# A change to a kernel

A Trainium2 kernel in raw Bass. Each change is traced through the code before it is run; then its result is given, and at the end why.

## The inputs

The reference program's inputs, by name, type and shape:

~~~text
x: float32 [16, 256, 256]
ctx_1024: float32 [16, 120, 256]
mask_Bx1xSxS2_ik1: int32 [16, 1, 256, 120]
L0_attn_pos_emb: float32 [2048, 256]
L0_attn_global_memory: float32 [1, 64, 256]
L0_attn_conv_w: float32 [256, 256, 4]
L0_attn_conv_b: float32 [256]
L0_attn_gate_w: float32 [512, 256]
L0_attn_gate_b: float32 [256]
L0_attn_out_w: float32 [256, 256]
L0_attn_out_b: float32 [256]
L0_xattn_Wq: float32 [256, 256]
L0_xattn_Wk: float32 [256, 256]
L0_xattn_Wv: float32 [256, 256]
L0_xattn_Wo: float32 [256, 256]
L0_ffn_router_w: float32 [8, 256]
L0_ffn_w1: float32 [8, 512, 256]
L0_ffn_w2: float32 [8, 256, 512]
L0_ffn_w3: float32 [8, 512, 256]
~~~

## The kernel

This version passes the check below. Parts that the changes do not touch are left out, as marked.

~~~python
from contextlib import ExitStack
import numpy as np
import concourse.bass as bass
from concourse import mybir
F32 = mybir.dt.float32
BF16 = mybir.dt.bfloat16
I32 = mybir.dt.int32
U32 = mybir.dt.uint32
ALU = mybir.AluOpType
ACT = mybir.ActivationFunctionType
AX_X = mybir.AxisListType.X
P = 128
D = 256
DT = D // P
H = 16
HD = D // H
HU = H // DT
NB = 16
S = 256
# ... lines 20 to 23 left out
KX = 120
E = 8
# ... lines 26 to 40 left out
SLOTS = len(Q_PARTS)
KS = SLOTS * HD
KX_ROWS = KS + HU
class Memory:
    def __init__(self, nc, a, ctx):
# ... lines 46 to 48 left out
        self.neg_ident = self.sb("neg_ident", [P, P], BF16)
        self.eps = self.sb("eps", [P, 4])
        self.scores = [self.ps(f"ps_scores{i}", [P, HU, P]) for i in range(2)]
        self.turn = self.ps("ps_turn", [P, HU, P])
        self.half = [self.turn[:, 4 * g:4 * g + 4, :] for g in range(2)]
# ... lines 54 to 57 left out
        self.q_stack, self.k_stack = (self.sb(n, [k, H * 2 * S], BF16) for n, k in (("q_stack", KX_ROWS), ("k_stack", KS)))
        self.wq, self.wo = (self.taps[:, :, t, :] for t in range(2))
        self.mask, self.zero = (
            [self.taps[:, i, t, 0:NT * KX].bitcast(I32).rearrange("p (n k) -> p n k", n=NT) for i in range(2)]
            for t in (2, 3))
        self.qs = [self.q_stack[0:KS, i * H * S:(i + 1) * H * S].rearrange("k (h t) -> k h t", h=H) for i in range(2)]
        self.ks = [self.k_stack[:, i * H * 2 * KX:(i + 1) * H * 2 * KX].rearrange("k (h r t) -> k h r t", h=H, r=2)
# ... lines 65 to 68 left out
        self.q_scr = [nc.dram_tensor(f"q_scr{i}", [3, D, S], BF16, kind="Internal").ap() for i in range(2)]
        self.k_scr = nc.dram_tensor("k_scr", [3, D, NB, KX], BF16, kind="Internal").ap()
        self.v_scr = nc.dram_tensor("v_scr", [NB, KX, H * 2 * HD], F32, kind="Internal").ap()
    def sb(self, name, shape, dt=F32, ctx=None):
        return (ctx or self.ctx).enter_context(self.nc.sbuf_tensor(name, shape, dt))
# ... lines 74 to 77 left out
def build(nc, a):
    with ExitStack() as ctx:
# ... lines 80 to 82 left out
        m.table = nc.dram_tensor("table", [N_TAB * P, 2], F32, kind="Internal").ap()
        m.xn_rows = nc.dram_tensor("xn_rows", [TOKENS + P, D], F32, kind="Internal").ap()
# ... lines 85 to 87 left out
def self_attention(m, ctx):
    nc, a = m.nc, m.a
    sb = lambda n, s, dt=F32: m.sb(n, s, dt, ctx)
    sem = lambda n: m.sem("sa_" + n)
    UPR = 2 * DT * NT
    OPR = UPR // 2
    R = 2
    NP = NB // R
# ... lines 96 to 104 left out
    wT = sb("wT", [P, DT, R, S])
    wp = sb("wp", [P, 3, DT, R, S], BF16)
    rest = sb("rest", [P, DT, S])
    gn = sb("gn", [P, D])
    gT = sb("gT", [P, DT, GK])
    gp = sb("gp", [P, 3, DT, GK], BF16)
    grest = sb("grest", [P, DT, GK])
    qs, ks = ([first[:].rearrange("k (h r t) -> k h r t", h=H, r=R), sb(n, [k, H, R, S], BF16)[:]]
              for first, n, k in ((m.q_stack, "qs1", KX_ROWS), (m.k_stack, "ks1", KS)))
    gs = [sb(f"gs{i}", [KX_ROWS, H, GK], BF16) for i in range(2)]
    vl = [sb(f"vl{i}", [P, NT, H, 2 * HD]) for i in range(2)]
    vg = [sb(f"vg{i}", [P, H, 2 * HD]) for i in range(2)]
    stats = [sb(f"stats{i}", [P, NT, 6]) for i in range(2)]
    mv = [sb(f"mv{i}", [P, NT, 2]) for i in range(2)]
    rstd = [sb(f"rstd{i}", [P, NT, 1]) for i in range(2)]
    rec = [sb(f"rec{i}", [P, H, 1]) for i in range(2)]
    att = [[sb(f"att{n}{kind}", [P, D]) for kind in range(2)] for n in range(NT)]
    memory = att[1][1]
    attT = sb("attT", [P, 2 * DT, S])
    tanhT = sb("tanhT", [P, DT, S])
# ... lines 125 to 138 stand in the diff
    x_first, first_in, conv_in, rest_in = sem("x_first"), sem("first_in"), sem("conv_in"), sem("rest_in")
    x_in = [sem("x_in0"), sem("x_in1")]
    pool_set, dve_set, bias_set = sem("pool_set"), sem("dve_set"), sem("bias_set")
    stepped, mv_done, rstd_done, norm_done, w_done = (
        sem(n) for n in ("stepped", "mv_done", "rstd_done", "norm_done", "w_done"))
    wT_made, wT_read, w_first, w_split = (sem(n) for n in ("wT_made", "wT_read", "w_first", "w_split"))
    row0_stored, w_stored = sem("row0_stored"), sem("w_stored")
    row0_stacked, w_stacked, g_stacked = (
        [sem(f"{n}{i}") for i in range(3)] for n in ("row0_stacked", "w_stacked", "g_stacked"))
    vl_done, xb_done, vg_done = sem("vl_done"), sem("xb_done"), sem("vg_done")
    mem_made, mem_read, conv_made, conv_read, gT_made, gT_read = (
        sem(n) for n in ("mem_made", "mem_read", "conv_made", "conv_read", "gT_made", "gT_read"))
    g_first, g_split, g_stored = (sem(n) for n in ("g_first", "g_split", "g_stored"))
    scored, maxed, shifted, exped, valued, out_copied = (
        sem(n) for n in ("scored", "maxed", "shifted", "exped", "valued", "out_copied"))
    max_turned, max_copied = sem("max_turned"), sem("max_copied")
    back_made, back_read, att_made, att_read = (
        sem(n) for n in ("back_made", "back_read", "att_made", "att_read"))
    gate_made, diff_done, tanh_done, half_done, mixed, proj_made, proj_read = (
        sem(n) for n in ("gate_made", "diff_done", "tanh_done", "half_done", "mixed", "proj_made", "proj_read"))
    ctx_in = [sem("ctx_in0"), sem("ctx_in1")]
    cT_made, cT_read, kv_made, k_read, k_first, v_read, k_split, k_stored = (
        sem(n) for n in ("cT_made", "cT_read", "kv_made", "k_read", "k_first", "v_read", "k_split", "k_stored"))
    v_stored = [sem("v_stored0"), sem("v_stored1")]
    N_FIRST, N_CONV, N_REST = 2 * 16, 4 * 16, 7 * 16
    side = [m.half[i].rearrange("p a b -> p (a b)") for i in range(2)]
    def unit(s):
        return s // 4, s % 2, s // 2 % 2
    def global_unit(b, s):
        return UPR // 2 * b + s // 2
    def sync_program(sp):
# ... lines 170 to 175 left out
        def stack(dst, scratch, parts, loaded, before, under_way, paced=True):
            for s, part in enumerate(parts):
                if paced and (s > 2 or under_way):
                    sp.wait_ge(loaded[s % 3], before + 16 * (s // 3))
                sp.dma_start(dst[s:KS:SLOTS], scratch[part].rearrange("(h d) t -> d h t", d=HD))\
                    .then_inc(loaded[s % 3], 16)
        def stack_first_pair(r, stored, stacked, paced):
            rows = w_scr[0][:, :, r * S:(r + 1) * S]
            sp.wait_ge(w_split, 3 * r + 3)
# ... lines 185 to 188 left out
        def stack_w(p):
            i = p % 2
            sp.wait_ge(w_split, 3 * R * (p + 1))
# ... lines 192 to 196 left out
            if p > 1:
                sp.wait_ge(shifted, R * UPR * (p - 1))
            stack(qs[i].rearrange("k h r t -> k h (r t)"), w_scr[i], Q_PARTS, w_stacked, 64 * p, False)
            stack(ks[i].rearrange("k h r t -> k h (r t)"), w_scr[i], K_PARTS, w_stacked, 64 * p + 32, True)
        def stack_g(p):
# ... lines 202 to 208 left out
            if p > 1:
                sp.wait_ge(shifted, R * UPR * (p - 1))
# ... lines 211 to 215 left out
        def store_keys_values(c):
            sp.wait_ge(k_split, 3 * c + 3)
# ... lines 218 to 228 left out
        def stack_cross_keys():
            sp.wait_ge(k_stored, 16 * R)
            sp.wait_ge(shifted, R * UPR * (NP - 1))
            for s, part in enumerate(K_PARTS):
                if s > 2:
                    sp.wait_ge(m.k_stacked[s % 3], 16)
                sp.dma_start(m.ks[0][s:KS:SLOTS].rearrange("k h r t -> k h (r t)"),
                             m.k_scr[part, :, 0:R, :].rearrange("(h d) r t -> d h (r t)", d=HD))\
                    .then_inc(m.k_stacked[s % 3], 16)
        def stack_cross_queries(r):
            sp.wait_ge(w_split, 3 * (NB + r) + 3)
# ... lines 240 to 269 left out
        for i in range(3):
            sp.wait_ge(m.k_stacked[i], 32)
            sp.wait_ge(m.q_stacked[i], 32 * R)
        sp.wait_ge(k_stored, 16 * NB)
        for stored in v_stored:
            sp.wait_ge(stored, 16 * NB // 2)
    def gpsimd_program(pool):
        def deviations(c):
            i = c % 2
            pool.wait_ge(mv_done, NT * c + NT)
            if c > 1:
                pool.wait_ge(norm_done, NT * (c - 1))
            pool.tensor_scalar(rstd[i][:], mv[i][:, :, 1:2], EPS, None, ALU.add).then_inc(rstd_done, 1)
            pool.wait_ge(rstd_done, 2 * c + 1)
            pool.tensor_tensor(rstd[i][:], rstd[i][:], m.eps[:, 0:1].unsqueeze(1).broadcast_to((P, NT, 1)),
                               ALU.pow).then_inc(rstd_done, 1)
        def add_pos(c):
            pool.wait_ge(norm_done, NT * c + NT)
            pool.tensor_tensor(w[c % 4][:], w[c % 4][:], pos[:], ALU.add).then_inc(w_done, 1)
        def add_out_bias(c):
# ... lines 290 to 300 stand in the diff
            pool.wait_ge(w_split, 3 * c + 2)
            pool.tensor_tensor(wp[:, 2, :, r, :], rest[:], wp[:, 1, :, r, :], ALU.subtract).then_inc(w_split, 1)
        def values_of(c):
            i, g = c % 2, slice(0, G) if c % R == 0 else slice(G, P)
            pool.wait_ge(w_done, c + 1)
            if c > 1:
                pool.wait_ge(valued, UPR * (c - 1))
            pool.tensor_copy(vl[i][:, :, :, 0:HD], w[c % 4][:].rearrange("p n (h d) -> p n h d", d=HD))\
                .then_inc(vl_done, 1)
            pool.wait_ge(conv_read, c // R + 1)
            pool.wait_ge(vl_done, c + 1)
            pool.tensor_copy(vg[i][g, :, 0:HD], gn[g, :].rearrange("p (h d) -> p h d", d=HD)).then_inc(vg_done, 1)
            pool.wait_ge(vg_done, c + 1)
        def split_g(p):
            pool.wait_ge(g_first, p + 1)
            pool.tensor_tensor(grest[:], gT[:], gp[:, 0, :, :], ALU.subtract).then_inc(g_split, 1)
            pool.wait_ge(g_split, 3 * p + 1)
            pool.tensor_copy(gp[:, 1, :, :], grest[:]).then_inc(g_split, 1)
# ... lines 319 to 325 stand in the diff
            pool.wait_ge(k_split, 3 * c + 1)
            pool.tensor_copy(kp[:, 1, :, :], krest[:]).then_inc(k_split, 1)
            pool.wait_ge(k_split, 3 * c + 2)
            pool.tensor_tensor(kp[:, 2, :, :], krest[:], kp[:, 1, :, :], ALU.subtract).then_inc(k_split, 1)
        def difference(b):
            pool.wait_ge(att_read, NT * b + NT)
            if b > 0:
                pool.wait_ge(proj_made, b)
            pool.tensor_tensor(diffT[:], attT[:, 0:DT, :], attT[:, DT:2 * DT, :], ALU.subtract).then_inc(diff_done, 1)
        def make_zero(r):
            pool.wait_ge(m.mask_in, 16 * r + 16)
            pool.tensor_scalar(m.zero[r], m.mask[r], 0.0, None, ALU.is_equal).then_inc(m.zero_done, 1)
        pool.memset(m.eps[:, 0:1], -0.5).then_inc(pool_set, 1)
        for i in range(2):
            pool.memset(vl[i][:], 1.0).then_inc(pool_set, 1)
            pool.memset(vg[i][:], 1.0).then_inc(pool_set, 1)
            pool.memset(vx[i][:], 1.0).then_inc(pool_set, 1)
        pool.memset(rowmax[1][:], 0.0).then_inc(pool_set, 1)
        pool.wait_ge(pool_set, 8)
        deviations(0)
# ... lines 346 to 352 left out
        pool.wait_ge(w_split, 6)
# ... lines 354 to 356 left out
        for i in range(2):
            pool.wait_ge(pool_set, 10 + i)
            pool.tensor_copy(gs[i][KS:, :, :].rearrange("j (f h) g -> j f h g", f=DT),
                             m.ident[KS:KX_ROWS, KS:KX_ROWS].unsqueeze(1).unsqueeze(3).broadcast_to((HU, DT, HU, GK)))\
# ... lines 361 to 398 left out
    def tensor_program(pe):
# ... lines 400 to 409 left out
        def compress(p):
            taps = [(k, t) for k in range(DT) for t in range(CK)]
            pe.wait_ge(wT_read, R * p + R)
            for n, (k, t) in enumerate(taps):
# ... lines 414 to 429 left out
        def scores(b, s):
            n, kind, f = unit(s)
            p, r, U = b // R, b % R, UPR * b + s
# ... lines 433 to 441 left out
            for h in range(HU):
                mm = pe.matmul(m.scores[0][:, h, :], ks[i][:, f * HU + h, r, n * P:(n + 1) * P],
                               qs[i][0:KS, f * HU + h, r, n * P:(n + 1) * P], start=(h % 4 == 0), stop=False,
                               skip_group_check=True)
            mm.then_inc(scored, 1)
        def queries_scores(b, s):
            n, kind, f = unit(s)
            p, r, U = b // R, b % R, UPR * b + s
            i = p % 2
            if s == 1:
                for loaded in g_stacked:
                    pe.wait_ge(loaded, 32 * p + 32)
            if U > 1:
                pe.wait_ge(maxed, U - 1)
            for h in range(HU):
                mm = pe.matmul(m.turn[:, h, :], qs[i][0:KS, f * HU + h, r, n * P:(n + 1) * P],
                               gs[i][0:KS, f * HU + h, r * G:r * G + P], start=(h % 4 == 0), stop=(h % 4 == 3),
                               skip_group_check=True)
            mm.then_inc(scored, 1)
        def turn_max(b, s):
            U = UPR * b + s
            pe.wait_ge(maxed, U + 1)
            if U > 1:
# ... lines 465 to 472 stand in the diff
            i = p % 2
            pe.wait_ge(max_copied, global_unit(b, s) + 1)
            for h in range(HU):
                mm = pe.matmul(m.scores[1][:, h, :], gs[i][:, f * HU + h, r * G:r * G + P],
                               qs[i][:, f * HU + h, r, n * P:(n + 1) * P], start=(h % 4 == 0), stop=(h % 4 == 3),
                               skip_group_check=True)
            mm.then_inc(shifted, 1)
        def subtract_max(b, s):
            pe.wait_ge(maxed, UPR * b + s + 1)
            for h in range(HU):
                mm = pe.matmul(m.scores[0][:, h, :], rowmax[0][:, h:h + 1].broadcast_to((P, P)),
                               m.neg_ident[:], start=False, stop=(h % 4 == 3), skip_group_check=True)
            mm.then_inc(shifted, 1)
        def values(b, s):
            n, kind, f = unit(s)
            i, U = b % 2, UPR * b + s
            if s == 0:
                pe.wait_ge(vl_done, b + 1)
                pe.wait_ge(vg_done, b + 1)
            if U == 0:
                pe.wait_ge(k_read, 1)
                pe.wait_ge(v_read, 1)
            elif kind == 0:
                pe.wait_ge(out_copied, U // 2)
            pe.wait_ge(exped, U + 1)
            for h in range(HU):
                v = vg[i][:, f * HU + h, :] if kind else vl[i][:, n, f * HU + h, :]
                j = h % 4
                mm = pe.matmul(m.out[32 * j:32 * j + 32, 2 * kind + h // 4, :], v, probs[s % 2][:, h, :], start=True,
                               stop=True, tile_position=(0, 32 * j), skip_group_check=True)
            mm.then_inc(valued, 1)
        def turn_back(b, n, kind, bank):
            pe.wait_ge(out_copied, OPR * b + 2 * n + 2)
            for f in range(2):
                for g in range(2):
                    mm = pe.transpose(bank[:, (2 * f + g) * P:(2 * f + g + 1) * P], outT[2 * n + f][:, 2 * kind + g, :],
                                      m.ident[:])
            mm.then_inc(back_made, 1)
        def turn_att(b, n, bank):
            pe.wait_ge(back_read, OPR * b + 2 * n + 2)
            for kind in range(2):
                for k in range(DT):
                    c = (kind * DT + k) * P
                    mm = pe.transpose(bank[:, c:c + P], att[n][kind][:, k * P:(k + 1) * P], m.ident[:])
# ... lines 517 to 531 left out
        def turn_c(c, bank):
            pe.wait_ge(ctx_in[c % 2], 16 * (c // 2 + 1))
            for k in range(DT):
                mm = pe.transpose(bank[:, k * KX:(k + 1) * KX], ctx_n[c % 2][:, k * P:(k + 1) * P],
                                  m.ident[0:KX, 0:KX])
            mm.then_inc(cT_made, 1)
        def keys_values(c, bank):
            pe.wait_ge(cT_read, c + 1)
            for o in range(DT):
                for k in range(DT):
                    pe.matmul(bank[:, o * KX:(o + 1) * KX], wk[:, k, o * P:(o + 1) * P], cT[:, k, :],
                              start=(k == 0), stop=(k == DT - 1))
            for k in range(DT):
                mm = pe.matmul(bank[0:KX, DT * KX:DT * KX + D], cT[:, k, :], wv[:, k, :], start=(k == 0),
# ... lines 546 to 550 left out
        turn_w(1, side[1])
        pe.wait_ge(conv_in, N_CONV)
        for k in range(DT):
            mm = pe.transpose(side[0][:, k * G:(k + 1) * G], memory[0:G, k * P:(k + 1) * P], m.ident[0:G, 0:G])
# ... lines 555 to 561 left out
        scores(0, 0)
        for b in range(NB + 1):
            p = b // R
            some, more, old, even, nxt = b < NB, b < NB - 1, b > 0, b % R == 0, b // R + 1 < NP
            last = b // R == NP - 1
            if some:
                if old:
                    pe.wait_ge(att_read, NT * (b - 1) + 1)
                else:
                    pe.wait_ge(mem_read, 1)
                    pe.wait_ge(wT_read, 2)
                queries_scores(b, 1)
                subtract_max(b, 0)
            if more:
                if old:
                    pe.wait_ge(proj_read, b - 1)
                else:
                    pe.wait_ge(gT_read, 1)
                turn_c(b + 1, m.misc)
            if old:
                values(b - 1, UPR - 1)
# ... lines 583 to 588 stand in the diff
                    turn_w(b + 2, m.misc)
                else:
                    turn_g(p + 1)
            elif last:
                pe.wait_ge(proj_read, b - 1)
                cross_queries(1)
# ... lines 595 to 603 stand in the diff
                queries_scores(b, 3)
                subtract_max(b, 2)
            if old:
                if (nxt or last) and even:
                    pe.wait_ge(wT_read, b + 3)
                elif nxt:
                    pe.wait_ge(gT_read, p + 2)
                elif last:
                    pe.wait_ge(m.q_read, 2)
                else:
                    pe.wait_ge(proj_read, b - 1)
                turn_back(b - 1, 1, 1, m.misc)
            if some:
                values(b, 1)
            if some:
                scores(b, 4)
# ... lines 620 to 632 stand in the diff
                    pe.wait_ge(v_read, b + 2)
                if (nxt or last) and even:
                    pe.wait_ge(wT_read, b + 4)
                queries_scores(b, 5)
                subtract_max(b, 4)
            if old:
                gate(b - 1)
            if some:
                values(b, 3)
            if some:
                scores(b, 6)
                turn_max(b, 5)
                turn_back(b, 0, 0, side[0])
                values(b, 4)
                keys_scores(b, 5)
            if (nxt or last) and even:
                if old:
                    pe.wait_ge(tanh_done, DT * b)
                if nxt:
                    compress(p + 1)
                else:
                    cross_queries(0)
            if some:
# ... lines 656 to 664 left out
                turn_back(b, 0, 1, m.misc)
                values(b, 5)
            if more:
                scores(b + 1, 0)
            if some:
                turn_max(b, 7)
                values(b, 6)
                pe.wait_ge(back_read, OPR * b + 2)
                turn_att(b, 0, side[0])
                keys_scores(b, 7)
            if old:
                project(b - 1)
    def scalar_program(act):
        def copy_wT(c, bank):
            act.wait_ge(wT_made, c + 1)
            if c > 1:
                act.wait_ge(w_split, 3 * (c - 2) + 1)
# ... lines 682 to 699 left out
            act.wait_ge(gT_made, p + 1)
            if p > 0:
                act.wait_ge(g_split, 3 * p)
            act.copy(gT[:].rearrange("p k (x g) -> p k x g", g=G)[:, :, 0:3:2, :],
                     m.misc[:, 0:DT * P].rearrange("p (k x g) -> p k x g", k=DT, g=G)).then_inc(gT_read, 1)
            act.wait_ge(gT_read, p + 1)
            if p > 0:
                act.wait_ge(g_stored, 16 * p)
            act.copy(gp[:, 0, :, :], gT[:]).then_inc(g_first, 1)
        def copy_cT(c, bank):
            act.wait_ge(cT_made, c + 1)
            if c > 0:
                act.wait_ge(kv_made, c)
            act.copy(cT[:], bank[:, 0:DT * KX].rearrange("p (k t) -> p k t", k=DT)).then_inc(cT_read, 1)
        def copy_keys_values(c, bank):
            act.wait_ge(kv_made, c + 1)
            if c > 0:
                act.wait_ge(k_split, 3 * c)
            act.copy(kT[:], bank[:, 0:DT * KX].rearrange("p (k t) -> p k t", k=DT)).then_inc(k_read, 1)
            if c > 1:
# ... lines 720 to 725 stand in the diff
            act.copy(kp[:, 0, :, :], kT[:]).then_inc(k_first, 1)
        whole_out = m.out[:].rearrange("p a b -> p (a b)")
        def exponentials(b, s):
            U = UPR * b + s
            act.wait_ge(shifted, U + 1)
            if U > 1:
                act.wait_ge(valued, U - 1)
            act.activation(probs[s % 2][:], m.scores[s % 2][:], ACT.Exp, scale=SCALE).then_inc(exped, 1)
        def copy_max(b, s):
            n, kind, f = unit(s)
            act.wait_ge(max_turned, global_unit(b, s) + 1)
            act.copy(qs[b // R % 2][KS:, f * HU:(f + 1) * HU, b % R, n * P:(n + 1) * P],
                     m.scores[1][KS:KX_ROWS, 0:1, :].broadcast_to((HU, HU, P))).then_inc(max_copied, 1)
        def copy_out(b, s):
            n, kind, f = unit(s)
            act.wait_ge(valued, UPR * b + s + 1)
            if b > 0:
                act.wait_ge(back_made, OPR * (b - 1) + 2 * n + 2)
            act.copy(outT[2 * n + f][:], m.out[:]).then_inc(out_copied, 1)
        def copy_attT(b, n, bank):
# ... lines 746 to 756 left out
        act.dma_start(conv_b[:], a["conv_b"].unsqueeze(0).broadcast_to((P, D))).then_inc(conv_in, 16)
        act.dma_start(memory[0:G, :], a["global_memory"][0]).then_inc(conv_in, 16)
        act.dma_start(memory[G:P, :], a["global_memory"][0]).then_inc(conv_in, 16)
        act.wait_ge(first_in, N_FIRST)
        act.dma_start(conv_w[:], a["conv_w"].rearrange("(k p) t o -> p k t o", p=P)).then_inc(conv_in, 16)
        act.dma_start(wk[:], a["WkT"].rearrange("(k p) o -> p k o", p=P)).then_inc(rest_in, 16)
        act.dma_start(wv[:], a["WvT"].rearrange("(k p) o -> p k o", p=P)).then_inc(rest_in, 16)
        for k in range(DT):
            act.dma_start(gate_b[:, k:k + 1], a["gate_b"][k * P:(k + 1) * P].unsqueeze(1)).then_inc(rest_in, 16)
        act.dma_start(gate_w[:], a["gate_w"].rearrange("(k p) o -> p k o", p=P)).then_inc(rest_in, 16)
        act.dma_start(out_w[:], a["out_w"].rearrange("(k p) o -> p k o", p=P)).then_inc(rest_in, 16)
        act.dma_start(out_b[:], a["out_b"].unsqueeze(0).broadcast_to((P, D))).then_inc(rest_in, 16)
        copy_wT(0, m.misc[:])
        first_w(0)
        copy_wT(1, side[1])
        first_w(1)
        act.wait_ge(mem_made, 1)
        act.copy(gT[:, :, G:2 * G], side[0][:, 0:DT * G].rearrange("p (k g) -> p k g", k=DT)).then_inc(mem_read, 1)
        act.wait_ge(mem_read, 1)
        copy_cT(0, whole_out)
# ... lines 777 to 782 stand in the diff
            last = b // R == NP - 1
            if some:
                exponentials(b, 0)
            if b + 1 < NB:
                copy_cT(b + 1, m.misc)
            if old:
                copy_out(b - 1, 7)
            if some:
                copy_max(b, 1)
            if nxt and even:
                copy_wT(b + 2, m.misc[:])
                first_w(b + 2)
            elif nxt:
                copy_gT(b // R + 1)
            elif last and even:
                copy_wT(b + 2, m.misc[:])
            elif last:
                copy_cross_queries(1)
                first_q(1)
            if some:
                exponentials(b, 1)
            if some:
                exponentials(b, 2)
                copy_out(b, 1)
            if some:
# ... lines 808 to 819 stand in the diff
                first_w(b + 3)
            if old:
                squash(b - 1)
            if some:
                copy_out(b, 3)
            if some:
                copy_max(b, 5)
                exponentials(b, 5)
            if last and even:
                copy_cross_queries(0)
                first_q(0)
            if some:
                exponentials(b, 6)
                copy_out(b, 5)
            if some:
                copy_max(b, 7)
                copy_attT(b, 0, side[0])
                exponentials(b, 7)
    def vector_program(dve):
        steps = 0
        def step(ins):
            nonlocal steps
# ... lines 842 to 854 left out
            step(ins)
            for n in range(NT):
                dve.bn_aggr(mv[i][:, n, :], stats[i][:, n, :]).then_inc(mv_done, 1)
        def apply_norm(c):
            dve.wait_ge(rstd_done, 2 * c + 2)
            if c > 3:
                dve.wait_ge(wT_made, c - 3)
                dve.wait_ge(vl_done, c - 3)
            for n in range(NT):
                dve.tensor_scalar(w[c % 4][:, n, :], m.xres[:, NT * (c % NB) + n, :], mv[c % 2][:, n, 0:1],
                                  rstd[c % 2][:, n, :], ALU.subtract, ALU.mult).then_inc(norm_done, 1)
        def add_conv_bias(p):
            dve.wait_ge(conv_made, p + 1)
            if p > 0:
                dve.wait_ge(gT_made, p)
                dve.wait_ge(vg_done, R * p)
            dve.tensor_tensor(gn[:], m.misc[:, 0:D], conv_b[:], ALU.add).then_inc(conv_read, 1)
        def maxima(b, s):
            n, kind, f = unit(s)
            U = UPR * b + s
# ... lines 875 to 881 stand in the diff
            sums = bank.rearrange("p (h d) -> p h d", h=H)
            dve.wait_ge(back_made, o + 1)
            if o > 1:
                dve.wait_ge(back_read, o - 1)
            step(dve.reciprocal(rec[kind][:], sums[:, :, HD:HD + 1]))
            if b > 0:
                dve.wait_ge(att_made, NT * (b - 1) + n + 1)
            dve.tensor_tensor(att[n][kind][:].rearrange("p (h d) -> p h d", d=HD), sums[:, :, 0:HD],
                              rec[kind][:].broadcast_to((P, H, HD)), ALU.mult).then_inc(back_read, 1)
        def mix_row(b):
            dve.wait_ge(tanh_done, DT * b + DT)
            dve.wait_ge(diff_done, b + 1)
            if b > 0:
                dve.wait_ge(proj_made, b)
            dve.scalar_tensor_tensor(mixT[:], tanhT[:], 1.0, diffT[:], ALU.add, ALU.mult).then_inc(half_done, 1)
            dve.wait_ge(half_done, b + 1)
            dve.scalar_tensor_tensor(mixT[:], mixT[:], 0.5, attT[:, DT:2 * DT, :], ALU.mult, ALU.add)\
                .then_inc(mixed, 1)
        def residual(b):
            x = m.xres[:, NT * b:NT * b + NT, :]
# ... lines 902 to 909 left out
        dve.tensor_scalar(m.neg_ident[:], m.ident[:], -1.0, None, ALU.mult).then_inc(dve_set, 1)
# ... lines 911 to 915 left out
        for b in range(NB + 1):
            some, more, old, even = b < NB, b < NB - 1, b > 0, b % R == 0
            ahead, nxt = b + 3 < NB + R, b // R + 1 < NP
            if some:
# ... lines 920 to 922 left out
            if some:
                maxima(b, 2)
            if old:
                divide(b - 1, 1, 0, side[1])
            if ahead:
                apply_norm(b + 3)
            if some:
# ... lines 930 to 932 left out
            if some:
                maxima(b, 4)
            if some:
                maxima(b, 5)
            if some:
                maxima(b, 6)
                divide(b, 0, 0, side[0])
# ... lines 940 to 943 left out
            if some:
# ... lines 945 to 956 left out
def cross_and_experts(m, ctx):
    nc, a = m.nc, m.a
    sb = lambda n, s, dt=F32: m.sb(n, s, dt, ctx)
    sem = lambda n: m.sem("xa_" + n)
    UPR = DT * NT
# ... lines 962 to 970 left out
    rest = sb("xrest", [P, DT, S])
    vx = [sb(f"vx{i}", [KX, H, 2 * HD]) for i in range(3)]
# ... lines 973 to 978 left out
    probs = [sb(f"xa_probs{i}", [P, HU, P]) for i in range(2)]
    probsT = [sb(f"xa_probsT{i}", [P, HU, P]) for i in range(2)]
    rowmax = [sb(f"xa_rowmax{i}", [P, HU], BF16) for i in range(2)]
# ... lines 982 to 984 left out
    records = [sb(f"records{i}", [n, P, 2]) for i, n in enumerate((N_EARLY, N_LATE))]
    before_f = sb("before_f", [P, P])
    before, ones = sb("before", [P, P], BF16), sb("ones", [P, P], BF16)
# ... lines 988 to 991 left out
    top = sb("top", [P, R * NT, E])
# ... lines 993 to 1001 left out
    base = sb("base", [P, E])
# ... lines 1003 to 1006 left out
        sb(n, [P, E]) for n in ("room", "tiles_e", "taken", "behind", "skipped"))
# ... lines 1008 to 1031 left out
    h_ps = [m.scores[i][:].rearrange("p (w c) t -> p w c t", w=2) for i in range(2)]
# ... lines 1033 to 1049 left out
    scored, masked, maxed, shifted, exped, turned, valued, out_copied = (
        sem(n) for n in ("scored", "masked", "maxed", "shifted", "exped", "turned", "valued", "out_copied"))
# ... lines 1052 to 1061 left out
    BATCHES = NB // R
    T = R * NT
# ... lines 1064 to 1071 left out
    def sync_program(sp):
# ... lines 1073 to 1090 left out
        def load_w13(r):
# ... lines 1092 to 1095 left out
            for j, name in enumerate(("w1T", "w3T")):
# ... lines 1097 to 1113 left out
        def stack(dst, parts, part_rows, loaded, before, half):
            for i in range(3):
# ... lines 1116 to 1118 left out
                sp.dma_start(dst[s:KS:SLOTS], part_rows(parts[s])).then_inc(loaded[i], 16)
# ... lines 1120 to 1124 left out
        def stack_q(b, half):
            i = b % 2
            if half == 0:
                sp.wait_ge(q_stored, 16 * b + 16)
                sp.wait_ge(scored, UPR * (b - 1))
            stack(qs[i], Q_PARTS, lambda part: q_scr[i][part].rearrange("(h d) t -> d h t", d=HD), q_stacked, 32 * b, half)
        def stack_k(p, half):
            if half == 0:
                for loaded in k_stacked:
                    sp.wait_ge(loaded, 32 * p)
                if p > 1:
                    sp.wait_ge(scored, R * UPR * (p - 1))
            rows = lambda part: m.k_scr[part, :, R * p:R * p + R, :].rearrange("(h d) r t -> d h (r t)", d=HD)
            stack(ks[p % 2].rearrange("k h r t -> k h (r t)"), K_PARTS, rows, k_stacked, 32 * p, half)
        def load_v(b):
            if b > 2:
                sp.wait_ge(valued, UPR * (b - 2))
# ... lines 1142 to 1184 left out
    def gpsimd_program(pool):
# ... lines 1186 to 1264 left out
        def make_zero(b):
            pool.wait_ge(mask_in, 16 * b + 16)
            pool.wait_ge(masked, UPR * (b - 1))
            pool.tensor_scalar(zero[b % 2], mask[b % 2], 0.0, None, ALU.is_equal).then_inc(zero_done, 1)
        def split_row(b):
# ... lines 1270 to 1273 left out
            pool.tensor_tensor(rest[:], qT[:], qp[:, 0, :, :], ALU.subtract).then_inc(q_split, 1)
            pool.wait_ge(q_split, 3 * c + 1)
            pool.tensor_copy(qp[:, 1, :, :], rest[:]).then_inc(q_split, 1)
            pool.wait_ge(q_split, 3 * c + 2)
            pool.tensor_tensor(qp[:, 2, :, :], rest[:], qp[:, 1, :, :], ALU.subtract).then_inc(q_split, 1)
# ... lines 1279 to 1324 left out
    def tensor_program(pe):
# ... lines 1326 to 1341 left out
        def scores(b, s):
            n, f = s // DT, s % DT
            i, U = b % 2, UPR * b + s
# ... lines 1345 to 1351 left out
            for h in range(HU):
                mm = pe.matmul(m.scores[s % 2][:, h, 0:KX], qs[i][:, f * HU + h, n * P:(n + 1) * P],
                               ks[b // R % 2][:, f * HU + h, b % R, :], start=(h % 4 == 0), stop=False, skip_group_check=True)
            mm.then_inc(scored, 1)
        def subtract_max(b, s):
            pe.wait_ge(maxed, UPR * b + s + 1)
            for g in range(2):
                mm = pe.matmul(m.scores[s % 2][:, 4 * g:4 * g + 4, 0:KX], m.neg_ident[:],
                               rowmax[s % 2][:, 4 * g:4 * g + 4].unsqueeze(2).broadcast_to((P, 4, KX)),
                               start=False, stop=True, skip_group_check=True)
            mm.then_inc(shifted, 1)
        def turn(b, s):
            U = UPR * b + s
# ... lines 1365 to 1369 left out
            for h in range(HU):
                mm = pe.transpose(m.turn[0:KX, h, :], probs[s % 2][:, h, 0:KX], m.ident[:])
            mm.then_inc(turned, 1)
        def values(b, s):
            f, U = s % DT, UPR * b + s
            if s == 0:
                pe.wait_ge(v_in[b % 3], 16 * (b // 3) + 16)
            pe.wait_ge(turn_read, U + 1)
            if f == 0 and U > 0:
                pe.wait_ge(out_copied, U // 2)
            for h in range(HU):
                j = h % 4
                mm = pe.matmul(m.out[32 * j:32 * j + 32, 2 * f + h // 4, :], vx[b % 3][:, f * HU + h, :],
                               probsT[s % 2][0:KX, h, :], start=True, stop=True, tile_position=(0, 32 * j),
                               skip_group_check=True)
            mm.then_inc(valued, 1)
        def turn_back(b, n):
            pe.wait_ge(out_copied, NT * b + n + 1)
            for g in range(4):
                mm = pe.transpose(m.misc[:, g * P:(g + 1) * P], outT[n][:, g, :], m.ident[:])
            mm.then_inc(back_made, 1)
# ... lines 1391 to 1400 left out
        def turn_row(r):
            pe.wait_ge(b_done, NT * r + NT)
            pe.wait_ge(turn_read, min(UPR * (r + 2) + 1, UPR * NB))
# ... lines 1404 to 1409 left out
        def logits(r):
# ... lines 1411 to 1415 left out
            if r < NB - 2:
                pe.wait_ge(exped, UPR * (r + 2) + 3)
                place = m.scores[0][:, 0:NT, KX:KX + E]
            else:
                pe.wait_ge(proj_read, NT * NB)
                pe.wait_ge(counts_read, BATCHES - 1)
                place = late_logits[r % 2]
            for n in range(NT):
                for k in range(DT):
                    mm = pe.matmul(place[:, n, :], bT[:, k, n * P:(n + 1) * P], routerT[:, k, :],
                                   start=(k == 0), stop=(k == DT - 1), skip_group_check=True)
            mm.then_inc(logits_made, 1)
        def count(k):
# ... lines 1429 to 1433 left out
            if k < BATCHES - 2:
                pe.wait_ge(exped, UPR * (R * k + 4) + 3)
                space = lambda i, n: m.scores[0][:, 3 + i:3 + i + n, KX:KX + E]
# ... lines 1437 to 1439 left out
            pe.matmul(space(1, T), before[:], sel[:, 0:T, :], start=True, stop=False, skip_group_check=True)
            for t in range(T - 1):
                pe.matmul(space(2 + t, T - 1 - t), ones[:], sel[:, t:t + 1, :].broadcast_to((P, T - 1 - t, E)),
                          start=False, stop=(t == T - 2), skip_group_check=True)
            for t in range(T):
                mm = pe.matmul(space(0, 1), ones[:], sel[:, t:t + 1, :], start=(t == 0), stop=(t == T - 1),
                               skip_group_check=True)
# ... lines 1447 to 1459 left out
        def count_within():
            pe.wait_ge(within_done, 1)
            for e in range(E):
                mm = pe.matmul(within_ps[:, e:e + 1], within[e], ones[:, 0:1], start=True, stop=True,
                               skip_group_check=True)
            mm.then_inc(lanes_counted, 1)
        def turn_x(r):
            if r == 0:
                pe.wait_ge(turn_read, UPR * NB)
# ... lines 1469 to 1474 left out
        def hidden(r):
            pe.wait_ge(xT_read, r + 1)
            pe.wait_ge(w13_in[r % 3], 32 * (r // 3) + 32)
            if r < 2:
                pe.wait_ge(exped, UPR * NB)
# ... lines 1480 to 1506 left out
        scores(0, 0)
        for b in range(NB):
            more, ahead, old, done = b < NB - 1, b < NB - 2, b > 0, b > 1
            scores(b, 1)
            if old:
# ... lines 1512 to 1515 left out
                turn_back(b - 1, 0)
            subtract_max(b, 0)
            if old:
                turn(b - 1, 3)
# ... lines 1520 to 1525 left out
            if old:
                values(b - 1, 2)
            scores(b, 2)
# ... lines 1529 to 1535 left out
            turn(b, 0)
# ... lines 1537 to 1540 left out
            if old:
                values(b - 1, 3)
            if done:
                turn_row(b - 2)
            scores(b, 3)
# ... lines 1546 to 1550 left out
            turn(b, 1)
            values(b, 0)
            if old:
                pe.wait_ge(proj_read, NT * (b - 1) + 1)
                turn_back(b - 1, 1)
# ... lines 1556 to 1559 left out
            if more:
                scores(b + 1, 0)
# ... lines 1562 to 1564 left out
            turn(b, 2)
            values(b, 1)
# ... lines 1567 to 1573 left out
        turn_back(r, 0)
        turn(r, 3)
        values(r, 2)
        turn_att(r, 0)
        values(r, 3)
# ... lines 1579 to 1582 left out
        turn_back(r, 1)
# ... lines 1584 to 1619 left out
    def scalar_program(act):
# ... lines 1621 to 1648 left out
        def exponentials(b, s):
            U = UPR * b + s
            act.wait_ge(shifted, U + 1)
            if U > 1:
                act.wait_ge(turned, U - 1)
            act.activation(probs[s % 2][:, :, 0:KX], m.scores[s % 2][:, :, 0:KX], ACT.Exp, scale=SCALE)\
                .then_inc(exped, 1)
        def evacuate(b, s):
            U = UPR * b + s
# ... lines 1658 to 1660 left out
            act.copy(probsT[s % 2][0:KX, :, :], m.turn[0:KX, :, :]).then_inc(turn_read, 1)
        def copy_out(b, s):
            U = UPR * b + s
# ... lines 1664 to 1691 left out
        for b in range(NB):
            ahead, old, done = b < NB - 2, b > 0, b > 1
            exponentials(b, 0)
# ... lines 1695 to 1702 left out
            exponentials(b, 1)
# ... lines 1704 to 1712 left out
            exponentials(b, 2)
# ... lines 1714 to 1716 left out
            exponentials(b, 3)
# ... lines 1718 to 1744 left out
    def vector_program(dve):
        steps = 0
        def step(ins):
            nonlocal steps
# ... lines 1749 to 1760 left out
        def copy_logits(r):
            place = m.scores[0][:, 0:NT, KX:KX + E] if r < NB - 2 else late_logits[r % 2]
            dve.wait_ge(logits_made, r + 1)
            dve.tensor_copy(logit[:, NT * r:NT * r + NT, :], place).then_inc(logits_read, 1)
        def copy_counts(k):
            place = m.scores[0][:, 3:4 + T, KX:KX + E] if k < BATCHES - 2 else late_counts
# ... lines 1767 to 1769 left out
            dve.tensor_copy(counts[:], place).then_inc(counts_read, 1)
# ... lines 1771 to 1791 left out
        def place(k):
# ... lines 1793 to 1797 left out
            step(dve.tensor_reduce(slotf[:, t0:t0 + T, :].rearrange("p t j -> p (t j)").unsqueeze(2),
                                   place_of[:].rearrange("p t j e -> p (t j) e"), AX_X, ALU.add))
# ... lines 1800 to 1818 left out
        def early_sources():
# ... lines 1820 to 1822 left out
            step(dve.tensor_reduce(source[:], skipped[:, 0:E - 1], AX_X, ALU.add))
            dve.tensor_tensor(source_i[0][:], source[:], lane[:], ALU.add).then_inc(listed, 1)
            name_experts(0, N_EARLY, taken_cum)
        def name_experts(r0, n, ends):
            step(dve.tensor_tensor(passed[:, 0:n], iota_t[0:1, 0:n].unsqueeze(2).broadcast_to((1, n, E)),
                                   ends[0:1, :].unsqueeze(1).broadcast_to((1, n, E)), ALU.is_ge))
            step(dve.tensor_reduce(expert_f[:, 0:n], passed[:, 0:n], AX_X, ALU.add))
# ... lines 1830 to 1835 left out
        def late_sources(ends):
# ... lines 1837 to 1840 left out
            step(dve.tensor_reduce(source[:], skipped[:, 0:E - 1], AX_X, ALU.add))
# ... lines 1842 to 1864 left out
        def find_gaps():
# ... lines 1866 to 1869 left out
            step(dve.tensor_reduce(last_gap[:], of_last[:], AX_X, ALU.add))
# ... lines 1871 to 1873 left out
        def fill_gaps():
            dve.wait_ge(lanes_counted, 2)
            step(dve.tensor_tensor(of_last[:], last_tile[:], within_ps.unsqueeze(2).broadcast_to((P, E, N_LATE)), ALU.mult))
            step(dve.tensor_reduce(way[:].unsqueeze(2), of_last[:].rearrange("p e r -> p r e"), AX_X, ALU.max))
# ... lines 1878 to 1900 left out
        def maxima(b, s):
            n, U = s // DT, UPR * b + s
            sc = m.scores[s % 2][:, :, 0:KX]
# ... lines 1904 to 1910 left out
            dve.copy_predicated(sc, zero[b % 2][:, n, :].unsqueeze(1).broadcast_to((P, HU, KX)),
                                masked_score[:].unsqueeze(2).broadcast_to((P, HU, KX))).then_inc(masked, 1)
            dve.wait_ge(masked, U + 1)
            dve.tensor_reduce(rowmax[s % 2][:], sc, AX_X, ALU.max).then_inc(maxed, 1)
# ... lines 1915 to 1930 left out
        for b in range(NB):
# ... lines 1932 to 1940 left out
            if 5 <= b < NB - 1 and b % 2 == 1:
                place((b - 5) // 2)
# ... lines 1943 to 1949 left out
            if not more:
                place(BATCHES - 3)
# ... lines 1952 to 1973 left out
        for n in range(2, N_ST + 1):
# ... lines 1975 to 1977 left out
            if n == 4:
                copy_counts(BATCHES - 2)
                place(BATCHES - 2)
# ... lines 1981 to 1985 left out
            if n == 11:
                copy_counts(BATCHES - 1)
                place(BATCHES - 1)
# ... lines 1989 to 2010 left out
def layout(x, ctx_1024, mask_Bx1xSxS2_ik1, L0_attn_pos_emb, L0_attn_global_memory, L0_attn_conv_w,
# ... lines 2012 to 2015 left out
    return {
        "x": c(x), "ctx": c(ctx_1024), "mask": c(np.reshape(mask_Bx1xSxS2_ik1, (NB, S, KX))),
# ... lines 2018 to 2031 left out
def kernel(**inputs):
# ... lines 2033 to 2036 left out
    aps = {name[3:]: nc.dram_tensor(name, array.shape, mybir.dt.from_np(array.dtype), kind="ExternalInput").ap()
           for name, array in arrays.items()}
    aps["out"] = nc.dram_tensor("out", (NB, S, D), F32, kind="ExternalOutput").ap()
    build(nc, aps)
    return run_bass_kernel_spmd(nc, [arrays], core_ids=[0]).results[0]["out"]
~~~

## The check

Each version is built for the chip and then run in the instruction-level simulator with its race detector on. The run must end, and the outputs must be finite and agree with the reference within bounds. A version can fail by a data race, a semaphore race, a deadlock, NaN or inf, wrong values, a read of memory that it has not written, or a refusal by the build. The simulator fills memory that was never written with NaN and refuses most reads of bytes that still belong to an earlier tile.

## Change 1, to the kernel above

~~~diff
--- before.py
+++ after.py
@@ -125,14 +125,14 @@
     diffT = sb("diffT", [P, DT, S])
     mixT = diffT
     probs = [sb(f"sa_probs{i}", [P, HU, P]) for i in range(2)]
-    rowmax = [sb(f"sa_rowmax{i}", [P, n], BF16) for i, n in enumerate((HU, 32))]
+    rowmax = [sb(f"sa_rowmax{i}", [P, n], BF16) for i, n in enumerate((HU, KX_ROWS))]
     outT = [sb(f"sa_outT{i}", [P, 4, P]) for i in range(4)]
     wk, wv = (sb(n + "_sb", [P, DT, D]) for n in ("WkT", "WvT"))
     ctx_n = [sb(f"ctx_n{i}", [KX, D]) for i in range(2)]
     cT = sb("cT", [P, DT, KX])
     kT = sb("kT", [P, DT, KX])
     kp = sb("kp", [P, 3, DT, KX], BF16)
-    krest = sb("krest", [P, DT, KX])
+    krest = rest[:, :, 0:KX]
     vx = [sb(f"sa_vx{i}", [KX, H, 2 * HD]) for i in range(2)]
     w_scr = [nc.dram_tensor(f"w_scr{i}", [3, D, R * S], BF16, kind="Internal").ap() for i in range(2)]
     g_scr = [nc.dram_tensor(f"g_scr{i}", [3, D, GK], BF16, kind="Internal").ap() for i in range(2)]
@@ -290,11 +290,16 @@
             x = m.xres[:, NT * c:NT * c + NT, :]
             pool.wait_ge(norm_done, NT * c + NT)
             pool.tensor_tensor(x, x, out_b[:].unsqueeze(1).broadcast_to((P, NT, D)), ALU.add).then_inc(xb_done, 1)
+        rows_split = keys_split = 0
         def split_w(c):
             r = c % R
             pool.wait_ge(w_first, c + 1)
+            nonlocal rows_split
+            if keys_split > 0:
+                pool.wait_ge(k_split, 3 * keys_split)
             if c > 0:
                 pool.wait_ge(w_split, 3 * c)
+            rows_split = c + 1
             pool.tensor_tensor(rest[:], wT[:, :, r, :], wp[:, 0, :, r, :], ALU.subtract).then_inc(w_split, 1)
             pool.wait_ge(w_split, 3 * c + 1)
             pool.tensor_copy(wp[:, 1, :, r, :], rest[:]).then_inc(w_split, 1)
@@ -319,7 +324,10 @@
             pool.wait_ge(g_split, 3 * p + 2)
             pool.tensor_tensor(gp[:, 2, :, :], grest[:], gp[:, 1, :, :], ALU.subtract).then_inc(g_split, 1)
         def split_k(c):
+            nonlocal keys_split
             pool.wait_ge(k_first, c + 1)
+            pool.wait_ge(w_split, 3 * rows_split)
+            keys_split = c + 1
             if c > 0:
                 pool.wait_ge(k_split, 3 * c)
             pool.tensor_tensor(krest[:], kT[:], kp[:, 0, :, :], ALU.subtract).then_inc(k_split, 1)
@@ -465,8 +473,8 @@
                 pe.wait_ge(exped, U - 1)
             else:
                 pe.wait_ge(pool_set, 12)
-            pe.matmul(m.scores[1][KS:, 0, :], rowmax[1][:], m.neg_ident[:], start=True, stop=True,
-                      tile_position=(0, KS), skip_group_check=True).then_inc(max_turned, 1)
+            pe.matmul(m.scores[1][0:KX_ROWS, 0, :], rowmax[1][:], m.neg_ident[:], start=True, stop=True,
+                      skip_group_check=True).then_inc(max_turned, 1)
         def keys_scores(b, s):
             n, kind, f = unit(s)
             p, r = b // R, b % R
@@ -583,6 +591,10 @@
             if some:
                 scores(b, 2)
                 turn_max(b, 1)
+            if old:
+                if not some:
+                    pe.wait_ge(maxed, UPR * b)
+                turn_back(b - 1, 1, 0, side[1])
             if nxt or last and even:
                 pe.wait_ge(cT_read, b + 2)
                 if even:
@@ -595,9 +607,6 @@
             if some:
                 values(b, 0)
                 keys_scores(b, 1)
-                pe.wait_ge(maxed, UPR * b + 2)
-            if old:
-                turn_back(b - 1, 1, 0, side[1])
             if some:
                 if old:
                     pe.wait_ge(back_read, OPR * (b - 1) + 3)
@@ -620,13 +629,13 @@
                 turn_max(b, 3)
             if old:
                 turn_att(b - 1, 1, m.misc)
-            if some:
-                values(b, 2)
-                keys_scores(b, 3)
             if (nxt or last) and even:
                 turn_w(b + 3, side[1])
             if more:
                 keys_values(b + 1, side[0])
+            if some:
+                values(b, 2)
+                keys_scores(b, 3)
             if some:
                 if more:
                     pe.wait_ge(k_read, b + 2)
@@ -720,6 +729,7 @@
                 act.wait_ge(v_stored[c % 2], 16 * (c // 2))
             act.copy(vx[c % 2][:, :, 0:HD], bank[0:KX, DT * KX:DT * KX + D].rearrange("p (h d) -> p h d", d=HD))\
                 .then_inc(v_read, 1)
+        def first_k(c):
             act.wait_ge(k_read, c + 1)
             if c > 0:
                 act.wait_ge(k_stored, 16 * c)
@@ -777,6 +787,7 @@
         copy_gT(0)
         act.wait_ge(pool_set, 8)
         copy_keys_values(0, whole_out)
+        first_k(0)
         act.wait_ge(bias_set, 1)
         for b in range(NB + 1):
             some, old, even, nxt = b < NB, b > 0, b % R == 0, b // R + 1 < NP
@@ -808,12 +819,14 @@
                 copy_max(b, 3)
             if old:
                 copy_attT(b - 1, 1, m.misc[:])
-            if some:
-                exponentials(b, 3)
             if (nxt or last) and even:
                 copy_wT(b + 3, side[1])
             if b + 1 < NB:
                 copy_keys_values(b + 1, side[0])
+            if some:
+                exponentials(b, 3)
+            if b + 1 < NB:
+                first_k(b + 1)
             if some:
                 exponentials(b, 4)
             if nxt and even:
@@ -875,7 +888,8 @@
             dve.wait_ge(scored, U + 1)
             if U > 1:
                 dve.wait_ge(shifted, U - 1)
-            dve.tensor_reduce(rowmax[kind][:, 0:HU], m.turn[:] if kind else m.scores[0][:], AX_X, ALU.max)\
+            place = rowmax[1][:, KS:KX_ROWS] if kind else rowmax[0][:]
+            dve.tensor_reduce(place, m.turn[:] if kind else m.scores[0][:], AX_X, ALU.max)\
                 .then_inc(maxed, 1)
         def divide(b, n, kind, bank):
             o = OPR * b + 2 * n + kind
~~~

### Trace

1. The diff, in order.
- `rowmax[1]` widens from 32 to `KX_ROWS` BF16 columns.
- `krest` becomes a view of `rest`.
- `split_w` and `split_k` gain Python counters `rows_split`/`keys_split` and cross waits on `w_split`/`k_split`.
- `turn_max` writes `m.scores[1][0:KX_ROWS, 0, :]` without a tile position.
- PE: `turn_back(b-1, 1, 0, side[1])` moves up behind `turn_max(b, 1)`, and a wait on `maxed` is removed.
- PE: `values(b, 2)` and `keys_scores(b, 3)` move below `turn_w(b+3)` and `keys_values(b+1)`.
- ACT: `first_k` is split off, and `exponentials(b, 3)` moves below `copy_wT(b+3)` and `copy_keys_values(b+1)`.
- DVE: `maxima` writes columns `KS:KX_ROWS` of `rowmax[1]`.

2. Sizes. The old matmul gave 32 output partitions at `tile_position=(0, KS)` into `m.scores[1][KS:]`, so KS = 96, and KX_ROWS = 96 + 8 = 104. `rowmax[1]` grows by 144 bytes per partition, while `krest` frees 2*120*4 = 960 bytes. Space shrinks.

3. Does the wider matmul read unwritten bytes? `pool.memset(rowmax[1][:], 0.0)` covers all 104 columns, and `turn_max` at U = 1 has `pe.wait_ge(pool_set, 12)`. Maxima land in columns 96..103, so output row 96+h is the negated maximum of head h, and rows 0..95 are zero. `copy_max` reads rows `KS:KX_ROWS`, which match. Contraction is 128 rows on both BF16 operands, the output is 104 partitions from 0 and 128 fp32 columns in one bank. Values and shape are sound.

4. Does writing rows 0..95 disturb a reader of `m.scores[1]`? Its full readers are the odd `exponentials`. `turn_max` at U waits `exped >= U - 1`, meaning unit U-2 was read. At U = 9 this is exped 8, unit 7 done. `start=True` clears bits over the bank in all written quadrants, by the Trainium skill's PSUM page. `keys_scores` then starts both banks afresh with `start=(h % 4 == 0)` after `max_copied`. Nothing accumulates across it.

5. `rowmax[1]` reuse: `maxima` at U waits `shifted >= U - 1`. For U = 11 this is 10 increments, the tenth from `keys_scores` of unit 9, behind `turn_max` of 9 on PE. The Trainium skill's TensorE page says matmuls complete in program order. The DVE write against the memset is the same overlap as before, since the memset always covered columns 0:8 too; the start-up wait on the DVE side is in left-out lines, and the new slice needs nothing beyond it. The place `[P, 8]` matches the reduce, and column 96 begins at byte 192, aligned.

6. `krest = rest[:, :, 0:KX]`: shape [128, 2, 120], equal to `kT`. Can `split_k` overwrite `rest` while `split_w` still reads it? After `split_w(c)`, `rows_split = c + 1`, and `split_k` waits `w_split >= 3c + 3`, the last of three increments. After rows 0 and 1 that is 6. In reverse, `split_w` waits `k_split >= 3 * keys_split`, which covers the third instruction of the last `split_k`. Waits name only instructions issued earlier on the same queue, so they cannot block for ever. This matters because the GPSIMD page says consecutive Pool instructions are no barrier between cores; here the waits exist. In `self_attention` the printed Pool users of `rest` are only `split_w` and `split_k`; `split_g` uses `grest`. The `nonlocal` lines stand before the names they bind are used.

7. Moved `turn_back(b-1, 1, 0, side[1])`. `side[1]` is heads 4..7 of `m.turn`, written by `queries_scores(b, 1)` and read by `maxima(b, 1)`. The removed wait was `maxed >= UPR*b + 2`. `turn_max(b, 1)` directly ahead waits `maxed >= U + 1` = 8b + 2, the same number. For b = 16, no `some`: the new `maxed >= 128` covers all units. So the bank is free.

8. Can that move hang? It waits `out_copied >= 4(b-1) + 4`, from `copy_out(b-1, 7)`. On ACT this is behind `exponentials(b, 0)` and `copy_cT(b+1)`, fed by `subtract_max(b, 0)` and `turn_c(b+1)`, both ahead on PE, with `values(b-1, 7)` too. No cycle. The reader `divide(b-1, 1, 0)` follows `maxima(b, 2)`, whose `scores(b, 2)` is also ahead. Before `m.turn` is rewritten, `queries_scores(b, 3)` keeps `back_read >= 4(b-1) + 3` and its own `maxed >= 8b + 2`. Order of `back_made` increments is unchanged.

9. PE: `turn_w(b+3, side[1])` and `keys_values(b+1, side[0])` now precede `keys_scores(b, 3)`. They overwrite `m.turn` after unit 3. `turn_max(b, 3)` stands ahead and waits `maxed >= 8b + 4`, so `maxima(b, 3)` has read both halves. `divide` of `side[1]` was waited for in step 8. The next writer, `queries_scores(b, 5)`, still waits `k_read`, `v_read >= b + 2` and `wT_read >= b + 4`. `keys_values` uses 240 + 256 = 496 columns of the 512. Increment order on `shifted` stays units 2, 3, 4.

10. ACT cycle? `exponentials(b, 3)` now follows `copy_wT(b+3)` and `copy_keys_values(b+1)`; PE issues their producers before `keys_scores(b, 3)`. `values(b, 2)` needs exped 8b + 3 and out_copied 4b + 1, from ACT items ahead. `keys_scores(b, 3)` needs `copy_max(b, 3)`, also ahead. PE and ACT agree.

11. Could Pool or SP owe the moved copies something that itself needs unit 3? `copy_keys_values(b+1)` waits `k_split >= 3(b+1)`; the Pool loop is left out. Printed Pool waits on `valued` are multiples of 8, and SP waits on `shifted` multiples of 16; 8b + 3 and 8b + 4 differ across no such threshold. `difference(b-1)` needs `copy_attT(b-1, 1)`, still ahead. `turn_w(b+3)` rests on `apply_norm(b+3)`, which DVE issues before `maxima(b, 4)` and after `divide(b-1, 1, 0)`, with nothing of unit 3's exponentials in its waits. `first_w(b+3)` stays behind `exponentials(b, 4)`, as before.

12. `first_k(b+1)` moved later: could Pool stand at `split_k(b+1)` while `turn_w(b+3)` needs a later Pool `add_pos(b+3)`? For even b the old ACT order already put `k_first` behind `copy_wT(b+3)`, so such a Pool order would have hung before. `first_k` keeps `k_read >= c + 1` and `k_stored >= 16c`; `kT` is rewritten only after `k_split >= 3c`, which follows `k_first`. `first_k(0)` is called after `copy_keys_values(0)`. All of c = 0..15 are covered.

13. Weighing. No fault was followed to a failure. The riskiest new access is the shared `rest` buffer, closed by `pool.wait_ge(w_split, 3 * rows_split)` and `pool.wait_ge(k_split, 3 * keys_split)`; next is the early `turn_back` into `side[1]`, closed by `turn_max`'s wait on `maxed`. The remaining doubt lies in the left-out Pool and DVE loops. The forecast is a pass.

Verdict before the run: it passes the check (chance of passing: 86 in 100).

### Result

The version passed the check. It also gave the right result on a Trainium2 chip.

## Why change 1 passed

A near version was refused by the build:

~~~text
AssertionError: ran out of SBUF while allocating tensor sa_vx1 (dt.float32[120, 16, 32]); need 2048B, have 1952B (base=227392, top=229344)
  line 82, in build: self_attention(m, c)
  line 136, in self_attention: vx = [sb(f"sa_vx{i}", [KX, H, 2 * HD]) for i in range(2)]
  line 90, in <lambda>: sb = lambda n, s, dt=F32: m.sb(n, s, dt, ctx)
  line 73, in sb: return (ctx or self.ctx).enter_context(self.nc.sbuf_tensor(name, shape, dt))
~~~

From that version to this one:

~~~diff
--- before.py
+++ after.py
@@ -126,5 +126,5 @@
     mixT = diffT
     probs = [sb(f"sa_probs{i}", [P, HU, P]) for i in range(2)]
-    rowmax = [sb(f"sa_rowmax{i}", [P, n], BF16) for i, n in enumerate((HU, P))]
+    rowmax = [sb(f"sa_rowmax{i}", [P, n], BF16) for i, n in enumerate((HU, KX_ROWS))]
     outT = [sb(f"sa_outT{i}", [P, 4, P]) for i in range(4)]
     wk, wv = (sb(n + "_sb", [P, DT, D]) for n in ("WkT", "WvT"))
@@ -133,5 +133,5 @@
     kT = sb("kT", [P, DT, KX])
     kp = sb("kp", [P, 3, DT, KX], BF16)
-    krest = sb("krest", [P, DT, KX])
+    krest = rest[:, :, 0:KX]
     vx = [sb(f"sa_vx{i}", [KX, H, 2 * HD]) for i in range(2)]
     w_scr = [nc.dram_tensor(f"w_scr{i}", [3, D, R * S], BF16, kind="Internal").ap() for i in range(2)]
@@ -291,9 +291,14 @@
             pool.wait_ge(norm_done, NT * c + NT)
             pool.tensor_tensor(x, x, out_b[:].unsqueeze(1).broadcast_to((P, NT, D)), ALU.add).then_inc(xb_done, 1)
+        rows_split = keys_split = 0
         def split_w(c):
             r = c % R
             pool.wait_ge(w_first, c + 1)
+            nonlocal rows_split
+            if keys_split > 0:
+                pool.wait_ge(k_split, 3 * keys_split)
             if c > 0:
                 pool.wait_ge(w_split, 3 * c)
+            rows_split = c + 1
             pool.tensor_tensor(rest[:], wT[:, :, r, :], wp[:, 0, :, r, :], ALU.subtract).then_inc(w_split, 1)
             pool.wait_ge(w_split, 3 * c + 1)
@@ -320,5 +325,8 @@
             pool.tensor_tensor(gp[:, 2, :, :], grest[:], gp[:, 1, :, :], ALU.subtract).then_inc(g_split, 1)
         def split_k(c):
+            nonlocal keys_split
             pool.wait_ge(k_first, c + 1)
+            pool.wait_ge(w_split, 3 * rows_split)
+            keys_split = c + 1
             if c > 0:
                 pool.wait_ge(k_split, 3 * c)
@@ -466,5 +474,5 @@
             else:
                 pe.wait_ge(pool_set, 12)
-            pe.matmul(m.scores[1][:, 0, :], rowmax[1][:], m.neg_ident[:], start=True, stop=True,
+            pe.matmul(m.scores[1][0:KX_ROWS, 0, :], rowmax[1][:], m.neg_ident[:], start=True, stop=True,
                       skip_group_check=True).then_inc(max_turned, 1)
         def keys_scores(b, s):
~~~

The deciding rule is capacity, and it comes from the message: `sa_vx1` needs 2048 B and 1952 B remain, so the near version is 96 B short. There `rowmax[1]` has 128 BF16 columns (256 B) and `krest` has its own 2 * 120 fp32 values (960 B). Counted without padding, trimming to the 104 columns of `KX_ROWS` gives back only 48 B, half the shortfall. `krest = rest[:, :, 0:KX]` gives back the other 960 B. Together that is 1008 B, so about 912 B stay free after `sa_vx1`. The kernel before the change fitted because its `rowmax[1]` took 64 B.

Sharing `rest` also adds a dependency. `split_w` and `split_k` both write it and read it back. The Trainium skill's GPSIMD page says a Pool instruction can read stale bytes where a different core wrote them. Here `rest` and `krest` both start at partition 0 and span all 128, so each core meets only bytes of its own partitions and that hazard does not arise. The waits order the two users explicitly all the same. `pool.wait_ge(w_split, 3 * rows_split)` holds the key split until the last row split has finished its third instruction. `pool.wait_ge(k_split, 3 * keys_split)` does the reverse. Both name increments of instructions already issued on Pool, so they add no cycle. The shared buffer without these waits was not run.

The trace in hindsight. The forecast was right. Step 6 decided it, closing the shared `rest` buffer in both directions; steps 7 to 10 closed the moved PE and ACT work. One reason in step 6 is false: the lack of a barrier between Pool cores is not why the cross waits matter, because both views of `rest` give every core the same partitions. Its account of what the waits cover is right. Step 2 gave the right sum, 144 B more against 960 B less, but left unsaid that the sharing is what makes the wider `rowmax[1]` fit. Step 5 left the start-up order of the DVE write to unseen lines, and steps 11 and 12 rested partly on the left-out Pool loop. The pass settles the deadlock doubt for this build; the race detector reported no memset overlap in its run.

To carry over. When a buffer grows in a nearly full SBUF and another becomes a view of a shared scratch to pay for it, add up the bytes of both, then check that each user of the scratch waits for the other's last read, even on the same Pool queue.
